# A change to a kernel

A Trainium2 kernel in raw Bass. Each change is traced through the code before it is run; then its result is given, and at the end why.

## The inputs

From the reference program:

~~~python
kernel_name = 'mk_adj_preln_d1_adj_r2_1bf779'
_drawn_inputs = setup_inputs
def setup_inputs(seed: int=0):
    np.random.seed(seed)
    _w = jnp.asarray
    def _rec_inputs():
        import jax
        import jax.numpy as jnp
        _gk = jax.random.key(seed)
        x = 0.0002141 + 1 * jax.random.normal(jax.random.fold_in(_gk, 1), (128, 64, 384), jnp.float32)
        _a = jax.random.bernoulli(jax.random.fold_in(_gk, 2), 0.125, (128, 64, 64))
        _a = jnp.logical_or(_a, jnp.swapaxes(_a, -1, -2))
        _a = jnp.logical_or(_a, jnp.eye(64, dtype=bool))
        adj = _a.astype(jnp.int32)
        return (x, adj)
    x, adj = _rec_inputs()
    def _L0_gnn_setup():
        import jax, jax.numpy as jnp
        import numpy as np
        B, S, HID, DEP, DS, NTYPES = (8, 128, 384, 64, 384, 45)
        NEG = -1000000000.0
        key = jax.random.key(seed)
        ks = jax.random.split(key, 10)
        sc = lambda fan_in: 1.0 / np.sqrt(fan_in)
        return {'h': jax.random.normal(ks[0], (B, S, HID), dtype=jnp.float32), 'dep_type_matrix': jax.random.randint(ks[1], (B, S, S), 0, NTYPES), 'dep_emb_table': jax.random.normal(ks[2], (NTYPES, DEP), dtype=jnp.float32), 'W1_w': jax.random.normal(ks[3], (HID + DEP, DS), dtype=jnp.float32) * sc(HID + DEP), 'W1_b': jnp.zeros((DS,), dtype=jnp.float32), 'W2_w': jax.random.normal(ks[4], (HID + DEP, DS), dtype=jnp.float32) * sc(HID + DEP), 'W2_b': jnp.zeros((DS,), dtype=jnp.float32), 'gcn_w': jax.random.normal(ks[5], (HID, HID), dtype=jnp.float32) * sc(HID), 'gcn_b': jnp.zeros((HID,), dtype=jnp.float32), 'Wo_w': jax.random.normal(ks[6], (DS, HID), dtype=jnp.float32) * sc(DS), 'Wo_b': jnp.zeros((HID,), dtype=jnp.float32)}
    _L0_gnn_all = _L0_gnn_setup()
    _L0_gnn_in = {k: v for k, v in _L0_gnn_all.items() if k in ('dep_emb_table', 'W1_w', 'W1_b', 'W2_w', 'W2_b', 'gcn_w', 'gcn_b', 'Wo_w', 'Wo_b')}
    del _L0_gnn_all
    return {'x': x, 'adj': adj, 'L0_gnn_dep_emb_table': _L0_gnn_in['dep_emb_table'], 'L0_gnn_W1_w': _L0_gnn_in['W1_w'], 'L0_gnn_W1_b': _L0_gnn_in['W1_b'], 'L0_gnn_W2_w': _L0_gnn_in['W2_w'], 'L0_gnn_W2_b': _L0_gnn_in['W2_b'], 'L0_gnn_gcn_w': _L0_gnn_in['gcn_w'], 'L0_gnn_gcn_b': _L0_gnn_in['gcn_b'], 'L0_gnn_Wo_w': _L0_gnn_in['Wo_w'], 'L0_gnn_Wo_b': _L0_gnn_in['Wo_b']}
def setup_inputs(seed=0):
    import zlib
    import numpy as np
    out = dict(_drawn_inputs(seed))
    spreads = {'L0_gnn_W1_b': (0.0, 0.1),
     'L0_gnn_W2_b': (0.0, 0.1),
     'L0_gnn_gcn_b': (0.0, 0.1),
     'L0_gnn_Wo_b': (0.0, 0.1)}
    factors = {}
    for name, (base, spread) in spreads.items():
        noise = np.random.default_rng([zlib.crc32(name.encode()), seed]).standard_normal(out[name].shape)
        drawn = base * np.exp(spread * noise) if base else spread * noise
        out[name] = jnp.asarray(drawn.astype(out[name].dtype))
    for name, factor in factors.items():
        out[name] = (out[name] * factor).astype(out[name].dtype)
    return out
~~~

## The kernel

This version passes the check below. Parts that the changes do not touch are left out, as marked.

~~~python
import concourse.bass as bass
from concourse import mybir
from contextlib import ExitStack
def gnn_layer_program(nc, x, adj, emb, W1, b1, W2, b2, gcn_w, gcn_b, Wo, bo, out):
    f32, f16, i32 = mybir.dt.float32, mybir.dt.float16, mybir.dt.int32
    ALU, ACT, AX = mybir.AluOpType, mybir.ActivationFunctionType, mybir.AxisListType
    P = 128
    GRAPHS, S, D = x.shape
    NT, DE = emb.shape
    DC = D // P
    KT = 4
    GT = P // S
    N = KT * P
    HALF = GRAPHS // GT // 2
    NSUP = GRAPHS * S // N
# ... lines 16 to 18 left out
    H_SCALE = 2.0 ** 10
    W_TOP = 2.0 ** 13
    PROJ = 2.0 ** -18
    A_SCALE = 2.0 ** 14
    Z_DOWN = 2.0 ** -14
    Y_SCALE = H_SCALE * PROJ
# ... lines 25 to 35 left out
    with ctx:
        def sb(name, shape, dt=f32):
            return ctx.enter_context(nc.sbuf_tensor(name, shape, dt))
        def sem(name):
# ... lines 40 to 46 stand in the diff
        bo_all = sb("bo_all", [P, 1, D])
        ident = sb("ident", [P, P])
        ident16 = sb("ident16", [P, P], f16)
        ones = sb("ones", [P, P])
        peak_part = sb("peak_part", [P, DC + 3])
# ... lines 52 to 62 left out
        scale = sb("scale", [P, 3])
# ... lines 64 to 73 left out
        gw_hi = sb("gw_hi", [P, DC, D + 1], f16)
        gw_lo = sb("gw_lo", [P, DC, D + 1], f16)
        wo_hi = sb("wo_hi", [P, DC, D], f16)
        wo_lo = sb("wo_lo", [P, DC, D], f16)
        x_all = sb("x_all", [P, NSUP, KT, D])
# ... lines 79 to 83 left out
        w1_raw, w2_raw, w1T = (x_all[:, NSUP - 4 + n, 0:DC, :] for n in range(3))
# ... lines 85 to 90 stand in the diff
        root_sq = sb("root_sq", [P, KT])[:, :]
# ... lines 92 to 96 left out
        ln_mul = sb("ln_mul", [P, KT])[:, :]
        ln_add = sb("ln_add", [P, KT])[:, :]
        h_tok = sb("h_tok", [P, KT, D])
        h_parts = sb("h_parts", [P, KT, 2, D], f16)
        hT = [sb(f"hT{b}", [P, KT * 2 * DC, P], f16) for b in range(2)]
        hT_parts = [t[:, :, :].rearrange("p (k n c) t -> p k n c t", k=KT, n=2) for t in hT]
        g_parts = sb("g_parts", [P, DC, KT * GT, 2, S], f16)
        hg_hi = sb("hg_hi", [P, KT, D], f16)
        hg_lo = sb("hg_lo", [P, KT, D], f16)
        hg_parts = sb("hg_parts", [P, KT, GT, D], f16)
        row_term = sb("row_term", [P, KT])
# ... lines 108 to 113 left out
        att_parts = sb("att_parts", [P, KT, 2, S], f16)
        attT_parts = sb("attT_parts", [P, KT, GT, S], f16)
        attT_hi = sb("attT_hi", [P, KT, GT, S], f16)
        z_hi = sb("z_hi", [P, DC, N], f16)
        z_lo = sb("z_lo", [P, DC, N], f16)
        norm_scratch = wider(NSUP - 7)
# ... lines 120 to 143 left out
        bank = [ctx.enter_context(nc.psum_tensor(f"bank{i}", [P, 512], f32)) for i in range(8)]
# ... lines 145 to 153 stand in the diff
        GCN_TOP, M_TOP, TYPE_TOP, WO_TOP = range(4)
        score_bank = bank[6][:, :].rearrange("p (k g j) -> p k g j", k=KT, g=GT)
        attT_bank = bank[7][:, :].bitcast(f16)[:, 0:N].rearrange("p (k g i) -> p k g i", k=KT, g=GT)
# ... lines 157 to 159 left out
        names = """score_copied summed masked hg_moved attT_copied attT_cleared ident16_made weighted
# ... lines 161 to 167 stand in the diff
            maxed exp_bias_ready exp_done inverted att_ready attT_done attT_high z_done z_copied z_high
# ... lines 169 to 172 left out
        (score_copied, summed, masked, hg_moved, attT_copied, attT_cleared, ident16_made, weighted,
# ... lines 174 to 180 stand in the diff
         scored, maxed, exp_bias_ready, exp_done, inverted, att_ready, attT_done, attT_high, z_done, z_copied,
# ... lines 182 to 186 left out
        LAST = NSUP - 1
# ... lines 188 to 194 stand in the diff
        @block.sync
        def _(sp):
            def load_x(s):
                sp.dma_start(x_all[:, s, :, :], x_rows[s, :, :, :]).then_inc(x1_loaded if s == 1 else x_loaded, 16)
            def store_out(s):
                sp.wait_ge(o_added, KT * (s + 1))
# ... lines 201 to 206 stand in the diff
            def move_hg(s):
# ... lines 208 to 218 stand in the diff
            sp.dma_start(gcn_raw[:, :, 0:D], gcn_w.rearrange("(c p) e -> p c e", p=P)).then_inc(gcn_loaded, 16)
# ... lines 220 to 249 left out
        def _(pool):
# ... lines 251 to 284 left out
            def main_coefficients(s):
# ... lines 286 to 295 stand in the diff
            pool.wait_ge(ident_made, 1)
            nc.gpsimd.tensor_copy(ident16[:, :], ident[:, :]).then_inc(ident16_made, 1)
# ... lines 298 to 321 left out
            def iteration(s, nxt=True, nxt2=True):
                if nxt:
                    token_low(s + 1)
                add_bias(s - 1)
                if nxt2:
                    main_coefficients(s + 2)
# ... lines 328 to 332 left out
            iteration(LAST, nxt=False, nxt2=False)
# ... lines 334 to 340 stand in the diff
            act.dma_start(w1_dep[0:DE, :], W1[D:D + DE, :]).then_inc(dep_loaded, 16)
            act.wait_ge(ones_made, 1)
            nc.scalar.activation(warm[:, :], ones[:, 0:1], ACT.Exp)
            def normalise(s, tiles=range(KT)):
                if tiles[0] == 0:
                    act.wait_ge(coef_ready, COEF_STEPS * (s + 1))
                    if isinstance(s, int) and s == 2:
                        act.wait_ge(early_t, 2)
# ... lines 349 to 358 stand in the diff
                    act.wait_ge(early_t, s)
                for k in tiles:
                    nc.scalar.activation(h_tok[:, k, :], x_all[:, s, k, :], ACT.Relu, bias=ln_add[:, k:k + 1],
                                         scale=ln_mul[:, k:k + 1]).then_inc(h_ready, 2)
            def early_high_part(s, c):
                act.wait_ge(early_t, s + 1)
                nc.scalar.activation(hT_parts[s][:, :, 0, c, :], early_bank[c], ACT.Relu).then_inc(early_high, 1)
            def gcn_high_part(c):
                act.wait_ge(weight_scales_ready, 1)
# ... lines 368 to 373 stand in the diff
                                     accum_out=peak_part[:, DC + 2:DC + 3]).then_inc(weight_peaks, 1)
            def g_high_part(s, c):
                act.wait_ge(g_done, DC * s + c + 1)
                if c == 0 and (not isinstance(s, int) or s >= 1):
                    act.wait_ge(s_done, s)
                nc.scalar.activation(g_parts[:, c, :, 0, :], g_bank[c], ACT.Identity,
                                     bias=pair_bias[:, c:c + 1], scale=PROJ).then_inc(g_high, 1)
            def g_whole(c):
                nc.scalar.activation(g_bank[c], g_bank[c], ACT.Identity,
                                     bias=pair_bias[:, c:c + 1], scale=PROJ).then_inc(g_copied, 1)
            def z_parts(s, c, z_bank):
                act.wait_ge(z_done, DC * s + c + 1)
                if c == 0 and (not isinstance(s, int) or s >= 1):
                    act.wait_ge(o_done, KT * s)
                nc.scalar.activation(z_hi[:, c, :], z_bank, ACT.Relu,
                                     bias=gcn_bias[:, c:c + 1], scale=Z_DOWN).then_inc(z_high, 1)
                nc.scalar.activation(z_bank, z_bank, ACT.Relu,
# ... lines 391 to 398 stand in the diff
                    act.wait_ge(adj_loaded, 16)
# ... lines 400 to 419 left out
            nc.scalar.activation(p_col[:, :], bank[6][:, DC:2 * DC], ACT.Copy).then_inc(q_copied, 1)
            m_copy(0)
            gcn_norm()
# ... lines 423 to 431 stand in the diff
            types_excess(0)
# ... lines 433 to 438 stand in the diff
                                     scale=scale[:, SC_M:SC_M + 1]).then_inc(m_high, 1)
            nc.scalar.activation(gw_hi[:, :, D], pair_vec[:, 1, :], ACT.Copy,
                                 scale=scale[:, SC_M:SC_M + 1]).then_inc(gw_high, 1)
# ... lines 442 to 457 left out
            def attention_out(s):
                act.wait_ge(attT_done, s)
                if not isinstance(s, int) or s >= 2:
# ... lines 461 to 485 stand in the diff
                        act.wait_ge(summed, GT * s + g)
# ... lines 487 to 510 stand in the diff
            iteration(LAST, nxt2=False)
# ... lines 512 to 515 left out
        def _(dve):
# ... lines 517 to 564 left out
            def magnitude(col, tensor, axis, counted):
                nc.vector.tensor_reduce(peak_part[:, col:col + 1], tensor, axis, ALU.max,
                                        apply_absolute_value=True).then_inc(counted, 1)
# ... lines 568 to 580 left out
            def low_part(low, raw, high, col):
                return nc.vector.scalar_tensor_tensor(low, raw, scale[:, col:col + 1], high,
                                                      ALU.mult, ALU.subtract)
            def hg_low_part(s, k):
# ... lines 585 to 604 stand in the diff
            scales(SC_GCN, SC_GCN + 1, 1)
            nc.vector.tensor_scalar(gcn_bias[:, :], gcn_raw[:, :, D], scale[:, SC_GCN:SC_GCN + 1], Y_SCALE,
                                    ALU.mult, ALU.mult).then_inc(weight_scales_ready, 1)
            statistics(1)
# ... lines 609 to 625 stand in the diff
            scales(SC_M, SC_M + 1, 6)
            dve.wait_ge(pairs_copied, 3)
# ... lines 628 to 650 left out
            def g_low_part(s, c):
                dve.wait_ge(g_copied, DC * s + c + 1)
                nc.vector.tensor_tensor(g_parts[:, c, :, 1, :], g_bank[c], g_parts[:, c, :, 0, :],
                                        ALU.subtract).then_inc(g_split, 1)
# ... lines 655 to 742 left out
            def z_low_part(s, c, z_bank):
                dve.wait_ge(z_copied, DC * s + c + 1)
                nc.vector.tensor_tensor(z_lo[:, c, :], z_bank, z_hi[:, c, :],
                                        ALU.subtract).then_inc(z_split, 1)
            def add_output(s, tiles):
                dve.wait_ge(x_biased, s + 1)
                for k in tiles:
                    dve.wait_ge(o_done, KT * s + k + 1)
                    nc.vector.scalar_tensor_tensor(x_all[:, s, k, :], bank[O_BANK[k]][:, 0:D],
                                                   out_scale[:, 0:1], x_all[:, s, k, :],
                                                   ALU.mult, ALU.add).then_inc(o_added, 1)
            def rows_and_low(s, k):
                dve.wait_ge(hg_high, KT * s + k + 1)
                nc.vector.tensor_scalar(row_term[:, k:k + 1], bank[HG_BANK[k]][:, D:D + 1], Y_SCALE,
                                        pq_scaled[:, 0:1], ALU.mult, ALU.add).then_inc(row_ready, 1)
                hg_low_part(s, k)
            def masked_scores(s):
# ... lines 760 to 796 left out
            def first_iteration():
# ... lines 798 to 800 left out
                dve.wait_ge(scale_step, 11)
                nc.vector.tensor_scalar(row_term[:, :], bank[7][:, 0:KT], Y_SCALE, pq_scaled[:, 0:1],
# ... lines 803 to 811 stand in the diff
# ... lines 812 to 819 left out
                for k in range(ACT_TILES, KT):
                    dve.wait_ge(coef_step, 19 + k - ACT_TILES)
                    nc.vector.tensor_scalar(h_parts[:, k, 0, :], h_tok[:, k, :], ln_mul[:, k:k + 1], None,
                                            ALU.mult).then_inc(coef_step, 1)
# ... lines 824 to 830 stand in the diff
                                        ALU.max).then_inc(scale_step, 1)
                scales(SC_WO, SC_WO + 1, 12)
                nc.vector.tensor_scalar(out_half[:, :], unscale[:, SC_GCN:SC_GCN + 1], 1.0 / Y_SCALE, None,
                                        ALU.mult).then_inc(wo_scale_ready, 1)
# ... lines 835 to 856 stand in the diff
                rows_and_low(s, DC)
                masked_scores(s)
                add_output(s - 1, range(2))
# ... lines 860 to 866 stand in the diff
            iteration(LAST, nxt2=False)
# ... lines 868 to 872 left out
        def _(pe):
# ... lines 874 to 883 left out
            def hg_read(tiles):
                pe.wait_ge(hg_split, tiles)
# ... lines 886 to 900 left out
            def peak_to_row(row, column, counted):
                nc.tensor.transpose(row, column, ident[:, :]).then_inc(counted, 1)
            def peak_to_all(wide, col, top, counted):
                pe.wait_ge(top, 1)
                nc.tensor.matmul(wide, ones[0:1, :], peak_one[0:1, col:col + 1], start=True,
                                 stop=True).then_inc(counted, 1)
# ... lines 907 to 922 left out
            for d in range(DC):
# ... lines 924 to 926 left out
                last.then_inc(m_done, 1)
# ... lines 928 to 945 stand in the diff
                        cols = slice(g * S, (g + 1) * S)
# ... lines 947 to 952 left out
            def g_chunk(c, half, before=None):
                split_product(bank[G_BANK[c]][:, :],
                              lambda d: (m_hi[:, d, c * P:(c + 1) * P], m_lo[:, d, c * P:(c + 1) * P]),
                              lambda d: (hT_parts[half][:, :, 0, d, :], hT_parts[half][:, :, 1, d, :]), before).then_inc(g_done, 1)
            pe.wait_ge(m_copied, DC)
            def chunk_ready(s):
                def wait(d):
# ... lines 960 to 963 left out
                    else:
# ... lines 965 to 978 stand in the diff
                hg_read(c + 1)
# ... lines 980 to 985 stand in the diff
# ... lines 986 to 1027 left out
            for k in range(KT):
                last = split_product(bank[7][:, k:k + 1],
                                     lambda d: (hT_parts[0][:, k, 0, d, :], hT_parts[0][:, k, 1, d, :]),
                                     lambda d: (gw_hi[:, d, D:D + 1], gw_lo[:, d, D:D + 1]))
# ... lines 1032 to 1111 stand in the diff
                    if k == DC:
                        hg_read(KT * s + DC)
# ... lines 1114 to 1119 stand in the diff
                    for k in range(KT):
                        if e == 0:
                            pe.wait_ge(o_added, KT * (LAST - 1) + k + 1)
# ... lines 1123 to 1126 left out
                pe.wait_ge(z_split, DC * (LAST + 1))
                for k in range(KT):
                    for e in range(DC):
# ... lines 1130 to 1142 stand in the diff
def kernel(**inputs):
# ... lines 1144 to 1158 left out
~~~

## The check

Each version is built for the chip and then run in the instruction-level simulator with its race detector on. The run must end, and the outputs must be finite and agree with the reference within bounds. A version can fail by a data race, a semaphore race, a deadlock, NaN or inf, wrong values, a read of memory that it has not written, or a refusal by the build. The simulator fills memory that was never written with NaN and refuses most reads of bytes that still belong to an earlier tile. The race detector takes semaphore waits and drains, with what follows from them, as order. Queue order serves between TensorE's matmuls and transposes, except in the row-tile case below; on another engine it does not order a compute instruction's write after an earlier compute instruction's read, whatever the distance. It also counts as data races, when nothing orders them, two engines on one PSUM bank and 32-partition quadrant, reads included; two matmuls from different row tiles of one tiling mode into one bank and quadrant; and two Pool instructions in which different Q7 cores both read or both write the same 16 partitions, the cores being counted from each operand's start partition. A wait on an engine's compute instruction covers its earlier compute instructions. Most reads of SBUF or PSUM bytes last written under another tensor's name are refused, padding included.

## Change 1, to the kernel above

~~~diff
--- before.py
+++ after.py
@@ -40,7 +40,7 @@
             return ctx.enter_context(nc.semaphore(name))
         e_col = sb("e_col", [DE + 1, 1])
         p_col = sb("p_col", [P, DC])
-        pq_part = sb("pq_part", [P, DC])
+        pair_row = sb("pair_row", [1, D + 1])
         pair_vec = sb("pair_vec", [P, 2, DC])
         pq_all = sb("pq_all", [P, 1])
         gcn_raw = sb("gcn_raw", [P, DC, D + 1])
@@ -85,6 +85,8 @@
         w1_dep, w2_dep = (x_all[0:DE + 1, NSUP - 4 + n, DC, :] for n in range(2))
         w2T, m_raw = wider(NSUP - 1), wider(NSUP - 5)
         wo_raw = x_all[:, NSUP - 10, 0:DC, :]
+        first_hg_hi, first_hg_lo = (x_all[:, NSUP - 4 + n, 0:2, :].bitcast(f16).rearrange("p a b -> p (a b)")
+                                    .rearrange("p (k d) -> p k d", k=KT) for n in range(2))
         stats6 = sb("stats6", [P, KT, 6])
         var_d = sb("var_d", [P, KT])[:, :]
         root = sb("root", [P, KT])[:, :]
@@ -145,9 +147,8 @@
         G_BANK, Z_BANK, HG_BANK, O_BANK = (0, 1, 2), (3, 4, 5), (0, 1, 2, 0), (3, 4, 5, 2)
         LAST_Z_BANK = (0, 1, 6)
         EARLY_BANK = (3, 4, 5)
-        FIRST_HG_BANK = (0, 1, 2, 4)
+        EARLY_HG_BANK = (0, 1, 2, 4)
         WARM_UP, KEEP_WARM = 10, 2
-        EARLY_WIDE = 2
         ACT_TILES = 2
         PAIRS, PAIR_PQ, ROW, WIDE, TYPE_ROW = slice(0, DC), DC, slice(P, 2 * P), 2 * P, slice(3 * P, 4 * P)
         WO_ROW, WO_WIDE, WO_BANK = slice(0, P), P, 6
@@ -161,7 +162,7 @@
             att_high w1_loaded w2_loaded dep_loaded gcn_loaded wo_loaded bo_loaded adj_loaded
             adj_rest_loaded gcn_b_loaded x_loaded x1_loaded ident_zeroed e_one e_loaded ident_made ones_made
             w_transposed w_copied pq_projected q_copied m_done m_copied weight_peaks m_peaks
-            gcn_row gcn_top gcn_wide m_norms m_row m_top m_wide type_row wo_row wo_top wo_wide wo_peak wo_scale_ready scale_step weight_scales_ready
+            gcn_row gcn_top gcn_wide m_norms peaks_cleared pair_row_done pair_row_copied h_shared m_row m_top m_wide type_row wo_row wo_top wo_wide wo_peak wo_scale_ready scale_step weight_scales_ready
             m_scale_ready m_high m_split gw_high gw_split gw_vector wo_high wo_split first_rows_done
             top_types top_read types_known early_t early_high early_low coef_step pairs_done pairs_copied consts_made bias_made stats_ready coef_ready h_ready h_split
             hT_landed g_done g_copied g_high g_split hg_done hg_high hg_split s_done scored
@@ -174,7 +175,7 @@
          att_high, w1_loaded, w2_loaded, dep_loaded, gcn_loaded, wo_loaded, bo_loaded, adj_loaded,
          adj_rest_loaded, gcn_b_loaded, x_loaded, x1_loaded, ident_zeroed, e_one, e_loaded, ident_made,
          ones_made, w_transposed, w_copied, pq_projected, q_copied, m_done, m_copied, weight_peaks, m_peaks,
-         gcn_row, gcn_top, gcn_wide, m_norms, m_row, m_top, m_wide, type_row, wo_row, wo_top, wo_wide, wo_peak, wo_scale_ready, scale_step, weight_scales_ready,
+         gcn_row, gcn_top, gcn_wide, m_norms, peaks_cleared, pair_row_done, pair_row_copied, h_shared, m_row, m_top, m_wide, type_row, wo_row, wo_top, wo_wide, wo_peak, wo_scale_ready, scale_step, weight_scales_ready,
          m_scale_ready, m_high, m_split, gw_high, gw_split, gw_vector, wo_high, wo_split, first_rows_done,
          top_types, top_read, types_known, early_t, early_high, early_low, coef_step, pairs_done, pairs_copied, consts_made, bias_made, stats_ready, coef_ready, h_ready, h_split,
          hT_landed, g_done, g_copied, g_high, g_split, hg_done, hg_high, hg_split, s_done,
@@ -188,7 +189,9 @@
         SC_M, SC_WO, SC_GCN = 0, 1, 2
         MOVES = 16 * 2 * GT
         def hg_banks(s):
-            return FIRST_HG_BANK if isinstance(s, int) and s == 0 else HG_BANK
+            return EARLY_HG_BANK if isinstance(s, int) and s < 2 else HG_BANK
+        def hg_pair(s):
+            return (first_hg_hi, first_hg_lo) if isinstance(s, int) and s == 0 else (hg_hi, hg_lo)
         def typed(eng):
             eng.wait_ge(types_known, 1)
             return eng.If(eng.value_load(has_types[0:1, 0:1], min_val=0, max_val=1))
@@ -201,6 +204,8 @@
                 sp.dma_start(out_rows[s, :, :, :], x_all[:, s, :, :]).then_inc(stored, 16)
             def transpose_h(s, half):
                 sp.wait_ge(h_split, s - 1)
+                if s == 2:
+                    sp.wait_ge(h_shared, KT - ACT_TILES)
                 sp.wait_ge(s_done, s - 1)
                 sp.dma_start_transpose(hT[half][:, :, :], h_parts[:, :, :, :].rearrange("p k n d -> p (k n d)"))\
                   .then_inc(hT_landed, 16)
@@ -208,11 +213,13 @@
                 sp.wait_ge(hg_split, KT * (s + 1))
                 if not isinstance(s, int) or s >= 1:
                     sp.wait_ge(z_done, DC * s)
+                high, low = hg_pair(s)
                 for g in range(GT):
                     rows = slice(g * S, (g + 1) * S)
-                    sp.dma_start(hg_parts[0:S, :, g, :], hg_lo[rows, :, :]).then_inc(hg_moved, 16)
-                    sp.dma_start(hg_parts[S:2 * S, :, g, :], hg_hi[rows, :, :]).then_inc(hg_moved, 16)
+                    sp.dma_start(hg_parts[0:S, :, g, :], low[rows, :, :]).then_inc(hg_moved, 16)
+                    sp.dma_start(hg_parts[S:2 * S, :, g, :], high[rows, :, :]).then_inc(hg_moved, 16)
             sp.dma_start(w1_raw, W1[0:D, :].rearrange("(c p) e -> p c e", p=P)).then_inc(w1_loaded, 16)
+            sp.dma_start(w2_raw, W2[0:D, :].rearrange("(c p) e -> p c e", p=P)).then_inc(w2_loaded, 16)
             sp.dma_start(w1_dep[DE:DE + 1, :], b1.rearrange("(o e) -> o e", o=1)).then_inc(dep_loaded, 16)
             sp.dma_start(w2_dep[DE:DE + 1, :], b2.rearrange("(o e) -> o e", o=1)).then_inc(dep_loaded, 16)
             load_x(0)
@@ -286,10 +293,13 @@
                 pool.wait_ge(stats_ready, s + 1)
                 if not isinstance(s, int) or s >= 1:
                     pool.wait_ge(h_ready, 2 * KT * s)
+                if isinstance(s, int) and s == 3:
+                    pool.wait_ge(h_shared, KT - ACT_TILES)
                 coefficients(s, stats6, ln_mul, ln_add, coef_ready)
             pool.dma_start(bo_all[:, 0, :], bo.partition_broadcast(P)).then_inc(bo_loaded, 16)
             for n, value in enumerate(const_values.values()):
                 nc.gpsimd.memset(const_all[:, n, :], value)
+            nc.gpsimd.memset(peak_part[:, :], 0.0).then_inc(peaks_cleared, 1)
             ins = nc.gpsimd.memset(minus_edge[:, :], -float(EDGE))
             ins.then_inc(consts_made, 1)
             pool.wait_ge(consts_made, 1)
@@ -334,7 +344,6 @@
             add_bias(LAST)
         @block.scalar
         def _(act):
-            act.dma_start(w2_raw, W2[0:D, :].rearrange("(c p) e -> p c e", p=P)).then_inc(w2_loaded, 16)
             act.wait_ge(e_one, 1)
             act.dma_start(e_col[0:DE, :], emb[EDGE, :].rearrange("(k o) -> k o", o=1)).then_inc(e_loaded, 16)
             act.dma_start(w2_dep[0:DE, :], W2[D:D + DE, :]).then_inc(dep_loaded, 16)
@@ -349,10 +358,11 @@
                     else:
                         act.wait_ge(h_split, s - 2)
                         act.wait_ge(hT_landed, 16 * (s - 2))
+                shared = isinstance(s, int) and s == 2
                 for k in tiles:
                     for to in (h_tok[:, k, :], h_parts[:, k, 0, :]):
                         nc.scalar.activation(to, x_all[:, s, k, :], ACT.Relu, bias=ln_add[:, k:k + 1],
-                                             scale=ln_mul[:, k:k + 1]).then_inc(h_ready, 1)
+                                             scale=ln_mul[:, k:k + 1]).then_inc(h_ready, KT // ACT_TILES if shared else 1)
             def early_normalise(s, tiles):
                 act.wait_ge(coef_ready, COEF_STEPS * (s + 1))
                 if s:
@@ -368,6 +378,7 @@
                 nc.scalar.activation(gw_hi[:, c, 0:D], gcn_raw[:, c, 0:D], ACT.Copy,
                                      scale=scale[:, SC_GCN:SC_GCN + 1]).then_inc(gw_high, 1)
             def gcn_norm():
+                act.wait_ge(peaks_cleared, 1)
                 act.wait_ge(gcn_loaded, 16)
                 act.wait_ge(gcn_b_loaded, 16)
                 nc.scalar.activation(norm_scratch, gcn_raw[:, :, :], ACT.Abs,
@@ -391,8 +402,13 @@
                                      bias=gcn_bias[:, c:c + 1], scale=Z_DOWN).then_inc(z_copied, 1)
             def hg_high_part(s, k):
                 act.wait_ge(hg_done, KT * s + k + 1)
-                nc.scalar.activation(hg_hi[:, k, :], bank[hg_banks(s)[k]][:, 0:D], ACT.Copy,
+                nc.scalar.activation(hg_pair(s)[0][:, k, :], bank[hg_banks(s)[k]][:, 0:D], ACT.Copy,
                                      scale=PROJ).then_inc(hg_high, 1)
+            def wo_norm():
+                act.wait_ge(wo_loaded, 16)
+                act.wait_ge(m_norms, DC + 1)
+                nc.scalar.activation(norm_scratch[:, :, 0:D], wo_raw[:, :, :], ACT.Abs,
+                                     accum_out=peak_part[:, DC + 1:DC + 2]).then_inc(wo_peak, 1)
             def types_excess(n):
                 if n == 0:
                     act.wait_ge(consts_made, 1)
@@ -423,9 +439,14 @@
             m_norm(0)
             m_copy(1)
             m_norm(1)
-            early_normalise(0, range(EARLY_WIDE, KT))
             m_copy(2)
             m_norm(2)
+            act.wait_ge(pair_row_done, 1)
+            nc.scalar.activation(pair_row[:, :], bank[7][0:1, 0:D + 1], ACT.Copy).then_inc(pair_row_copied, 1)
+            act.wait_ge(pair_row_copied, 1)
+            act.wait_ge(m_norms, DC)
+            nc.scalar.activation(norm_scratch[0:1, 0, 0:D], pair_row[:, 0:D], ACT.Abs,
+                                 accum_out=peak_part[0:1, DC:DC + 1]).then_inc(m_norms, 1)
             for c in range(DC):
                 gcn_high_part(c)
                 early_high_part(0, c)
@@ -433,6 +454,7 @@
             hg_high_part(0, 0)
             types_excess(1)
             hg_high_part(0, 1)
+            wo_norm()
             act.wait_ge(m_scale_ready, 1)
             for c in range(DC):
                 nc.scalar.activation(m_hi[:, c, :], m_raw[:, c, 0:D], ACT.Copy,
@@ -461,25 +483,7 @@
                     act.wait_ge(z_done, DC * (s - 1))
                 nc.scalar.activation(attT_parts[:, :, :, :], attT_bank[:, :, :, :],
                                      ACT.Copy).then_inc(attT_copied, 1)
-            def iteration(s, prev=True, prev2=True, nxt2=True):
-                if prev:
-                    for c in range(0 if prev2 else 1, DC):
-                        g_high_part(s, c)
-                        if c == 1 and prev2:
-                            attention_out(s)
-                        g_whole(c)
-                    if not prev2:
-                        attention_out(s)
-                        act.wait_ge(wo_scale_ready, 1)
-                        nc.scalar.activation(wo_hi[:, :, :], wo_raw[:, :, :], ACT.Copy,
-                                             scale=scale[:, SC_WO:SC_WO + 1]).then_inc(wo_high, 1)
-                        normalise(2, range(0, ACT_TILES))
-                    for c in range(DC):
-                        z_parts(s - 1, c, bank[Z_BANK[c]][:, :])
-                        if c == 0:
-                            act.wait_ge(z_done, DC * s)
-                        hg_high_part(s, c)
-                    hg_high_part(s, DC)
+            def move_scores(s):
                 act.wait_ge(s_done, s + 1)
                 for g in range(GT):
                     if g:
@@ -487,24 +491,55 @@
                     to, at = slice(g * S, (g + 1) * S), slice((1 - g) * S, (2 - g) * S)
                     nc.scalar.activation(score_moved[to, :, :], score_bank[at, :, g, :],
                                          ACT.Copy).then_inc(score_copied, 1)
-                if nxt2 and prev:
-                    normalise(s + 2, range(0, 2))
-                if not prev:
-                    act.wait_ge(wo_loaded, 16)
-                    act.wait_ge(m_norms, DC)
-                    nc.scalar.activation(norm_scratch[:, :, 0:D], wo_raw[:, :, :], ACT.Abs,
-                                         accum_out=peak_part[:, DC + 1:DC + 2]).then_inc(wo_peak, 1)
-                    g_high_part(1, 0)
-                    g_whole(0)
+            def exponentials(s):
                 act.wait_ge(exp_bias_ready, s + 1)
                 for k in range(KT):
                     nc.scalar.activation(scores[:, k, :], scores[:, k, :], ACT.Exp,
                                          bias=exp_bias[:, k:k + 1], scale=exp_scale[:, 0:1],
                                          accum_out=row_sum[:, k:k + 1]).then_inc(exp_done, 1)
-                if nxt2 and prev:
+            def second_round():
+                move_scores(0)
+                hg_high_part(1, 0)
+                normalise(2, range(0, 1))
+                hg_high_part(1, 1)
+                exponentials(0)
+                hg_high_part(1, 2)
+                normalise(2, range(1, ACT_TILES))
+                hg_high_part(1, 3)
+                g_high_part(1, 0)
+                g_whole(0)
+                act.wait_ge(wo_scale_ready, 1)
+                nc.scalar.activation(wo_hi[:, :, :], wo_raw[:, :, :], ACT.Copy,
+                                     scale=scale[:, SC_WO:SC_WO + 1]).then_inc(wo_high, 1)
+                g_high_part(1, 1)
+                attention_out(1)
+                g_whole(1)
+                g_high_part(1, 2)
+                g_whole(2)
+                for c in range(DC):
+                    z_parts(0, c, bank[Z_BANK[c]][:, :])
+                move_scores(1)
+                exponentials(1)
+                normalise(3)
+            def iteration(s, nxt2=True):
+                for c in range(DC):
+                    g_high_part(s, c)
+                    if c == 1:
+                        attention_out(s)
+                    g_whole(c)
+                for c in range(DC):
+                    z_parts(s - 1, c, bank[Z_BANK[c]][:, :])
+                    if c == 0:
+                        act.wait_ge(z_done, DC * s)
+                    hg_high_part(s, c)
+                hg_high_part(s, DC)
+                move_scores(s)
+                if nxt2:
+                    normalise(s + 2, range(0, 2))
+                exponentials(s)
+                if nxt2:
                     normalise(s + 2, range(2, KT))
-            iteration(0, prev=False, prev2=False)
-            iteration(1, prev2=False)
+            second_round()
             with act.Fori(2, LAST - 1) as s:
                 iteration(s)
             iteration(LAST - 1, nxt2=False)
@@ -585,20 +620,19 @@
                 dve.wait_ge(hg_high, KT * s + k + 1)
                 if not isinstance(s, int) or s >= 1:
                     dve.wait_ge(hg_moved, MOVES * s)
-                nc.vector.scalar_tensor_tensor(hg_lo[:, k, :], bank[hg_banks(s)[k]][:, 0:D], PROJ,
-                                               hg_hi[:, k, :], ALU.mult, ALU.subtract).then_inc(hg_split, 1)
+                high, low = hg_pair(s)
+                nc.vector.scalar_tensor_tensor(low[:, k, :], bank[hg_banks(s)[k]][:, 0:D], PROJ,
+                                               high[:, k, :], ALU.mult, ALU.subtract).then_inc(hg_split, 1)
             for c in range(DC):
                 dve.wait_ge(w_transposed, DC + c + 1)
                 nc.vector.tensor_copy(w2T[:, c, 0:D], bank[3 + c][:, 0:D]).then_inc(w_copied, 1)
             statistics(0)
             first_coefficients()
             dve.wait_ge(coef_ready, COEF_STEPS)
-            for k in range(EARLY_WIDE):
+            for k in range(KT):
                 nc.vector.tensor_scalar(h_tok[:, k, :], x_all[:, 0, k, :], ln_mul[:, k:k + 1], ln_add[:, k:k + 1],
                                         ALU.mult, ALU.add).then_inc(h_ready, 2)
             row_top(GCN_TOP, bank[6][0:1, ROW], gcn_row, gcn_top)
-            dve.wait_ge(q_copied, 2)
-            nc.vector.tensor_tensor(pq_part[:, :], w2T[:, :, D], p_col[:, :], ALU.mult).then_inc(q_copied, 1)
             dve.wait_ge(gcn_wide, 1)
             nc.vector.tensor_scalar(peak[:, SC_GCN:SC_GCN + 1], bank[6][:, WIDE:WIDE + 1], TINY, None,
                                     ALU.max).then_inc(scale_step, 1)
@@ -609,17 +643,14 @@
             for c in range(DC):
                 gcn_low_part(c)
                 early_low_part(0, c)
-            dve.wait_ge(pairs_done, 1)
-            nc.vector.tensor_copy(pair_vec[:, 0, :], bank[7][:, PAIRS]).then_inc(pairs_copied, 1)
-            nc.vector.tensor_copy(pq_all[:, :], bank[7][:, PAIR_PQ:PAIR_PQ + 1]).then_inc(pairs_copied, 1)
-            dve.wait_ge(pairs_copied, 1)
-            magnitude(DC, pair_vec[:, 0, :], AX.X, m_peaks)
-            dve.wait_ge(m_norms, DC)
-            dve.wait_ge(m_peaks, 1)
+            dve.wait_ge(m_norms, DC + 1)
             nc.vector.tensor_reduce(peak_row[:, :], peak_part[:, 0:DC + 1], AX.X, ALU.max).then_inc(m_peaks, 1)
             dve.wait_ge(m_copied, DC)
             nc.vector.tensor_copy(pair_vec[:, 1, :], m_raw[:, :, D]).then_inc(pairs_copied, 1)
             row_top(M_TOP, bank[7][0:1, ROW], m_row, m_top)
+            dve.wait_ge(pairs_done, 1)
+            nc.vector.tensor_copy(pair_vec[:, 0, :], bank[6][:, PAIRS]).then_inc(pairs_copied, 1)
+            nc.vector.tensor_copy(pq_all[:, :], bank[6][:, PAIR_PQ:PAIR_PQ + 1]).then_inc(pairs_copied, 1)
             dve.wait_ge(m_wide, 1)
             nc.vector.tensor_scalar(peak[:, SC_M:SC_M + 1], bank[7][:, WIDE:WIDE + 1], TINY, None,
                                     ALU.max).then_inc(scale_step, 1)
@@ -803,9 +834,27 @@
                                         ALU.mult, ALU.add).then_inc(row_ready, KT)
                 dve.wait_ge(bias_made, 2)
                 masked_scores(0)
-                g_low_part(1, 0)
+                rows_and_low(1, 0)
+                rows_and_low(1, 1)
                 row_top(WO_TOP, bank[WO_BANK][0:1, WO_ROW], wo_row, wo_top)
                 attention(0, prev=False)
+                rows_and_low(1, 2)
+                output_scale()
+                rows_and_low(1, 3)
+                shared_normalise(2)
+                g_low_part(1, 0)
+                g_low_part(1, 1)
+                attention_high(1, prev2=False)
+                dve.wait_ge(wo_high, 1)
+                low_part(wo_lo[:, :, :], wo_raw[:, :, :], wo_hi[:, :, :], SC_WO).then_inc(wo_split, 1)
+                g_low_part(1, 2)
+                for c in range(DC):
+                    z_low_part(0, c, bank[Z_BANK[c]][:, :])
+                statistics(3)
+                masked_scores(1)
+                add_output(0, range(2))
+                attention(1)
+                add_output(0, range(2, KT))
             def shared_normalise(s):
                 dve.wait_ge(coef_ready, COEF_STEPS * (s + 1))
                 nc.vector.tensor_tensor(first["sum"], stats6[:, :, 1], stats6[:, :, 4], ALU.add).then_inc(coef_step, 1)
@@ -824,7 +873,7 @@
                 for k in range(ACT_TILES, KT):
                     dve.wait_ge(coef_step, 19 + k - ACT_TILES + KT - ACT_TILES)
                     nc.vector.scalar_tensor_tensor(h_parts[:, k, 1, :], h_tok[:, k, :], ln_mul[:, k:k + 1],
-                                                   h_parts[:, k, 0, :], ALU.mult, ALU.subtract).then_inc(h_ready, 2)
+                                                   h_parts[:, k, 0, :], ALU.mult, ALU.subtract).then_inc(h_shared, 1)
             def output_scale():
                 dve.wait_ge(wo_wide, 1)
                 nc.vector.tensor_scalar(peak[:, SC_WO:SC_WO + 1], bank[WO_BANK][:, WO_WIDE:WO_WIDE + 1], TINY, None,
@@ -835,22 +884,13 @@
                 dve.wait_ge(wo_scale_ready, 1)
                 nc.vector.tensor_scalar(out_scale[:, :], out_half[:, :], unscale[:, SC_WO:SC_WO + 1], None,
                                         ALU.mult).then_inc(scale_step, 1)
-            def iteration(s, prev2=True, nxt2=True):
-                if prev2:
-                    g_low_part(s, 0)
-                    attention_high(s)
+            def iteration(s, nxt2=True):
+                g_low_part(s, 0)
+                attention_high(s)
                 g_low_part(s, 1)
-                if not prev2:
-                    output_scale()
                 g_low_part(s, 2)
-                if not prev2:
-                    attention_high(s, prev2)
-                    shared_normalise(2)
                 if nxt2:
                     statistics(s + 2)
-                if not prev2:
-                    dve.wait_ge(wo_high, 1)
-                    low_part(wo_lo[:, :, :], wo_raw[:, :, :], wo_hi[:, :, :], SC_WO).then_inc(wo_split, 1)
                 for c in range(DC):
                     z_low_part(s - 1, c, bank[Z_BANK[c]][:, :])
                     rows_and_low(s, c)
@@ -860,7 +900,6 @@
                 attention(s)
                 add_output(s - 1, range(2, KT))
             first_iteration()
-            iteration(1, prev2=False)
             with dve.Fori(2, LAST - 1) as s:
                 iteration(s)
             iteration(LAST - 1, nxt2=False)
@@ -928,18 +967,12 @@
                 if d == 1:
                     pe.wait_ge(weight_peaks, 1)
                     peak_to_row(bank[6][0:1, ROW], peak_part[:, DC + 2:DC + 3], gcn_row)
-            for e in range(DC):
-                for c in range(DC):
-                    nc.tensor.matmul(bank[7][:, e:e + 1], w2T[:, c, e * P:(e + 1) * P], p_col[:, c:c + 1],
-                                     start=(c == 0), stop=(c == DC - 1))
-                if e == 1:
-                    peak_to_all(bank[6][:, WIDE:WIDE + 1], GCN_TOP, gcn_top, gcn_wide)
+            peak_to_all(bank[6][:, WIDE:WIDE + 1], GCN_TOP, gcn_top, gcn_wide)
+            for c in range(DC):
+                last = nc.tensor.matmul(bank[7][0:1, 0:D + 1], p_col[:, c:c + 1], w2T[:, c, :],
+                                        start=(c == 0), stop=(c == DC - 1))
+            last.then_inc(pair_row_done, 1)
             early_transposes(0)
-            pe.wait_ge(q_copied, 3)
-            for c in range(DC):
-                last = nc.tensor.matmul(bank[7][:, PAIR_PQ:PAIR_PQ + 1], ones[:, :], pq_part[:, c:c + 1],
-                                        start=(c == 0), stop=(c == DC - 1))
-            last.then_inc(pairs_done, 1)
             def scores_of(s, half):
                 for k in range(KT):
                     for g in range(GT):
@@ -965,14 +998,19 @@
                         pe.wait_ge(hT_landed, 16 * (s - 1))
                 return wait
             for k in range(KT):
-                split_product(bank[FIRST_HG_BANK[k]][:, 0:D],
+                split_product(bank[EARLY_HG_BANK[k]][:, 0:D],
                               lambda d: (hT_parts[0][:, k, 0, d, :], hT_parts[0][:, k, 1, d, :]),
                               lambda d: (gw_hi[:, d, 0:D], gw_lo[:, d, 0:D]),
                               chunk_ready(0) if k == 0 else None).then_inc(hg_done, 1)
                 if k == 0:
-                    pe.wait_ge(m_peaks, 2)
-                    pe.wait_ge(pairs_copied, 3)
+                    pe.wait_ge(m_peaks, 1)
+                    pe.wait_ge(pair_row_copied, 1)
                     peak_to_row(bank[7][0:1, ROW], peak_row[:, :], m_row)
+                    for c in range(DC):
+                        nc.tensor.matmul(bank[6][:, c:c + 1], pair_row[0:1, c * P:(c + 1) * P], ones[0:1, 0:1],
+                                         start=True, stop=True)
+                    nc.tensor.matmul(bank[6][:, PAIR_PQ:PAIR_PQ + 1], ones[0:1, :], pair_row[0:1, D:D + 1],
+                                     start=True, stop=True).then_inc(pairs_done, 1)
                 if k == 1:
                     peak_to_all(bank[7][:, WIDE:WIDE + 1], M_TOP, m_top, m_wide)
             for c in range(DC):
@@ -980,6 +1018,7 @@
                 g_chunk(c, 0, (lambda d: pe.wait_ge(m_split, d + 1)) if c == 0 else None)
                 if c == 1:
                     pe.wait_ge(top_read, 3)
+                    pe.wait_ge(pairs_copied, 3)
                     peak_to_row(bank[6][0:1, TYPE_ROW], top_row[:, :], type_row)
             hg_read(KT)
             with typed(pe):
@@ -1032,80 +1071,45 @@
             last.then_inc(first_rows_done, 1)
             pe.wait_ge(g_split, DC)
             scores_of(0, 0)
-            def iteration(s, half, prev2=True, cur=True):
-                def transposed_attention():
-                    pe.wait_ge(att_ready, s)
-                    if prev2:
-                        pe.wait_ge(attT_high, GT * (s - 1))
-                        pe.wait_ge(attT_copied, s - 1)
-                    else:
-                        pe.wait_ge(ident16_made, 1)
+            def transposed_attention(s):
+                pe.wait_ge(att_ready, s)
+                if not isinstance(s, int) or s >= 2:
+                    pe.wait_ge(attT_high, GT * (s - 1))
+                    pe.wait_ge(attT_copied, s - 1)
+                else:
+                    pe.wait_ge(ident16_made, 1)
+                for k in range(KT):
+                    last = nc.tensor.transpose(attT_bank[:, k, :, :], att_parts[:, k, :, :], ident16[:, :])
+                last.then_inc(attT_done, 1)
+            def hg_tile(s, k, half):
+                split_product(bank[hg_banks(s)[k]][:, 0:D + 1],
+                              lambda d: (hT_parts[half][:, k, 0, d, :], hT_parts[half][:, k, 1, d, :]),
+                              lambda d: (gw_hi[:, d, :], gw_lo[:, d, :]),
+                              chunk_ready(1) if isinstance(s, int) and s == 1 and k == 0 else None).then_inc(hg_done, 1)
+            def aggregation(s, z_bank):
+                pe.wait_ge(attT_high, GT * s)
+                pe.wait_ge(attT_copied, s)
+                hg_read(KT * s)
+                pe.wait_ge(hg_moved, MOVES * s)
+                high = hg_pair(s - 1)[0]
+                for c in range(DC):
+                    if not isinstance(s, int) or 2 <= s <= LAST:
+                        pe.wait_ge(o_added, KT * (s - 2) + c + 1)
+                    if isinstance(s, int) and s == 1 and c == 1:
+                        hg_read(2 * KT)
+                    if isinstance(s, int) and s > LAST and c == 2:
+                        pe.wait_ge(score_copied, GT * NSUP)
+                        pe.wait_ge(summed, GT * NSUP)
                     for k in range(KT):
-                        last = nc.tensor.transpose(attT_bank[:, k, :, :], att_parts[:, k, :, :], ident16[:, :])
-                    last.then_inc(attT_done, 1)
-                def hg_tile(k):
-                    if k < DC:
-                        pe.wait_ge(g_split, DC * s + k + 1)
-                    else:
-                        hg_read(KT * s + 1)
-                    split_product(bank[HG_BANK[k]][:, 0:D + 1],
-                                  lambda d: (hT_parts[half][:, k, 0, d, :], hT_parts[half][:, k, 1, d, :]),
-                                  lambda d: (gw_hi[:, d, :], gw_lo[:, d, :])).then_inc(hg_done, 1)
-                def aggregation():
-                    pe.wait_ge(attT_high, GT * s)
-                    pe.wait_ge(attT_copied, s)
-                    hg_read(KT * s)
-                    pe.wait_ge(hg_moved, MOVES * s)
-                    z_bank = Z_BANK if cur else LAST_Z_BANK
-                    for c in range(DC):
-                        if prev2 and cur:
-                            pe.wait_ge(o_added, KT * (s - 2) + c + 1)
-                        if not cur and c == 2:
-                            pe.wait_ge(score_copied, GT * NSUP)
-                            pe.wait_ge(summed, GT * NSUP)
-                        for k in range(KT):
-                            cols = slice(c * P, (c + 1) * P)
-                            nc.tensor.matmul(bank[z_bank[c]][:, k * P:(k + 1) * P], hg_hi[:, k, cols],
-                                             attT_hi[:, k, :, :], start=True, stop=False)
-                            for g in range(GT):
-                                at = k * P + g * S
-                                last = nc.tensor.matmul(bank[z_bank[c]][:, at:at + S], hg_parts[:, k, g, cols],
-                                                        attT_parts[:, k, g, :], start=False, stop=(g == GT - 1))
-                        last.then_inc(z_done, 1)
-                if not cur:
-                    transposed_attention()
-                    aggregation()
-                    return
-                for c in range(DC):
-                    if c == 0:
-                        hg_read(KT * s)
-                    if c == DC - 1 and prev2:
-                        pe.wait_ge(o_added, KT * (s - 1))
-                    g_chunk(c, half, chunk_ready(s) if c == 0 else None)
-                    if c == 1 and prev2:
-                        transposed_attention()
-                    if c == 1 and not prev2:
-                        pe.wait_ge(score_copied, GT)
-                        pe.wait_ge(summed, GT)
-                        pe.wait_ge(wo_peak, 1)
-                        peak_to_row(bank[WO_BANK][0:1, WO_ROW], peak_part[:, DC + 1:DC + 2], wo_row)
-                if not prev2:
-                    peak_to_all(bank[WO_BANK][:, WO_WIDE:WO_WIDE + 1], WO_TOP, wo_top, wo_wide)
-                hg_tile(0)
-                if not prev2:
-                    transposed_attention()
-                    hg_tile(1)
-                aggregation()
-                for k in range(1 if prev2 else 2, KT):
-                    hg_tile(k)
-                pe.wait_ge(g_split, DC * (s + 1))
-                pe.wait_ge(score_copied, GT * s)
-                pe.wait_ge(summed, GT * s)
-                if not prev2:
-                    pe.wait_ge(wo_scale_ready, 1)
-                scores_of(s, half)
-                if not prev2:
-                    pe.wait_ge(wo_split, 1)
+                        cols = slice(c * P, (c + 1) * P)
+                        nc.tensor.matmul(bank[z_bank[c]][:, k * P:(k + 1) * P], high[:, k, cols],
+                                         attT_hi[:, k, :, :], start=True, stop=False)
+                        for g in range(GT):
+                            at = k * P + g * S
+                            last = nc.tensor.matmul(bank[z_bank[c]][:, at:at + S], hg_parts[:, k, g, cols],
+                                                    attT_parts[:, k, g, :], start=False, stop=(g == GT - 1))
+                    last.then_inc(z_done, 1)
+            def output(s):
                 pe.wait_ge(z_split, DC * s)
                 for k in range(KT):
                     rows = slice(k * P, (k + 1) * P)
@@ -1114,6 +1118,49 @@
                     split_product(bank[O_BANK[k]][:, 0:D],
                                   lambda e: (z_hi[:, e, rows], z_lo[:, e, rows]),
                                   lambda e: (wo_hi[:, e, :], wo_lo[:, e, :])).then_inc(o_done, 1)
+            def second_round():
+                for k in range(KT):
+                    hg_tile(1, k, 1)
+                    if k == 1:
+                        pe.wait_ge(score_copied, GT)
+                        pe.wait_ge(summed, GT)
+                        pe.wait_ge(wo_peak, 1)
+                        peak_to_row(bank[WO_BANK][0:1, WO_ROW], peak_part[:, DC + 1:DC + 2], wo_row)
+                    if k == 2:
+                        peak_to_all(bank[WO_BANK][:, WO_WIDE:WO_WIDE + 1], WO_TOP, wo_top, wo_wide)
+                for c in range(DC):
+                    hg_read(KT + c + 1)
+                    g_chunk(c, 1)
+                    if c == 1:
+                        transposed_attention(1)
+                aggregation(1, Z_BANK)
+                pe.wait_ge(g_split, DC * 2)
+                pe.wait_ge(wo_scale_ready, 1)
+                scores_of(1, 1)
+                pe.wait_ge(wo_split, 1)
+                output(1)
+            def iteration(s, half):
+                for c in range(DC):
+                    if c == 0:
+                        hg_read(KT * s)
+                    if c == DC - 1:
+                        pe.wait_ge(o_added, KT * (s - 1))
+                    g_chunk(c, half, chunk_ready(s) if c == 0 else None)
+                    if c == 1:
+                        transposed_attention(s)
+                for k in range(KT):
+                    if k < DC:
+                        pe.wait_ge(g_split, DC * s + k + 1)
+                    else:
+                        hg_read(KT * s + 1)
+                    hg_tile(s, k, half)
+                    if k == 0:
+                        aggregation(s, Z_BANK)
+                pe.wait_ge(g_split, DC * (s + 1))
+                pe.wait_ge(score_copied, GT * s)
+                pe.wait_ge(summed, GT * s)
+                scores_of(s, half)
+                output(s)
             def last_output():
                 for e in range(DC):
                     pe.wait_ge(z_high, DC * LAST + e + 1)
@@ -1130,13 +1177,14 @@
                         last = nc.tensor.matmul(bank[O_BANK[k]][:, 0:D], z_lo[:, e, k * P:(k + 1) * P],
                                                 wo_hi[:, e, :], start=False, stop=(e == DC - 1))
                     last.then_inc(o_done, 1)
-            iteration(1, 1, prev2=False)
+            second_round()
             with pe.Fori(1, LAST // 2) as pair:
                 iteration(2 * pair, 0)
                 iteration(2 * pair + 1, 1)
             iteration(LAST - 1, 0)
             iteration(LAST, 1)
-            iteration(LAST + 1, 0, cur=False)
+            transposed_attention(LAST + 1)
+            aggregation(LAST + 1, LAST_Z_BANK)
             last_output()
 _INS = ['x', 'adj', 'L0_gnn_dep_emb_table', 'L0_gnn_W1_w', 'L0_gnn_W1_b', 'L0_gnn_W2_w', 'L0_gnn_W2_b',
         'L0_gnn_gcn_w', 'L0_gnn_gcn_b', 'L0_gnn_Wo_w', 'L0_gnn_Wo_b']
~~~

### Trace

1. Hunks in diff order.
 - `pq_part` becomes `pair_row` [1, 385]. `first_hg_hi/lo` are f16 views of `x_all` slots 12 and 13, tiles 0:2 (NSUP = 128*64/512 = 16).
 - `EARLY_HG_BANK` (0,1,2,4) serves s<2. New semaphores: `peaks_cleared`, `pair_row_done`, `pair_row_copied`, `h_shared`.
 - SP: `transpose_h(2)` waits `h_shared`, `move_hg` uses `hg_pair`, and the w2 load moves from ACT to SP. Pool: a wait in `main_coefficients(3)` and a memset of `peak_part`.
 - ACT: new `h_ready` steps, `wo_norm` moved earlier, the pair row copied and summed, and `second_round` replaces iterations 0 and 1.
 - DVE: four early `h_tok` tiles, the pair copies from bank 6, and a longer `first_iteration`.
 - PE: pair row into bank 7, pair columns into bank 6, then `second_round`, `aggregation`, `hg_tile`, `output`.

2. Size and legality of the views. Two tiles of 384 fp32 are 3072 bytes, which is 1536 f16 = 4*384, so the rearrange fits k=KT. The w1_dep and w2_dep rows use tile 3 (DC), so they are not touched. w1_raw and w2_raw are overlaid; `hg_high_part(0,0)` waits `hg_done`, which PE raises after its weight transposes, so the old reads are finished. All of these bytes carry the name x_all.

3. Do x loads into slots 12 and 13 overwrite these views too soon? `aggregation(1)` reads `hg_pair(0)[0]`, and `move_hg(0)` reads both. PE waits `hg_moved, MOVES * s` before `z_done` 3, and `move_hg(1)` waits `z_done` 3 on SP, so any load queued after it is ordered. The position of the load calls is left out, so this rests on no printed fault.

4. Pair row. PE writes `bank[7][0:1, 0:D + 1]`: K=128, M=1, N=385, 1540 bytes, inside one bank. `w2T[:, c, :]` has 385 columns, and column D yields sum p*q, which replaces `pq_part`. Does removing `q_copied` 3 lose an order? The old `p_col` matmuls stood ahead of that wait, so they never relied on it; their own wait is in the left-out lines. ACT copies after `pair_row_done`, and the next PE write to bank 7 follows `pe.wait_ge(pair_row_copied, 1)`.

5. Bank 6 pair columns. Each matmul takes a slice of `pair_row[0:1, ...]` and one of `ones[0:1, ...]`, K=1, out [128,1], `start=True, stop=True`. Each group ends at once, so the clearing of bits by later groups, which the Trainium skill's PSUM page describes, loses nothing. The earlier DVE read of the GCN wide column precedes `weight_scales_ready`, which gates the gw parts the hg product uses. The next PE write to bank 6 follows the added `pairs_copied` 3. DVE produces that from `pair_vec[:,1]`, `pair_vec[:,0]` and `pq_all`, three increments.

6. Peaks. Column DC is now written on partition 0 only; is the rest unwritten when `peak_part[:, 0:DC + 1]` is reduced? The Pool memset covers [P, DC+3], and ACT waits `peaks_cleared` in `gcn_norm`, ahead of every `m_norm`. DVE waits `m_norms, DC + 1`, 4 increments. The sum of magnitudes bounds the old maximum, so no f16 overflow arises.

7. Scratch order. The pair-row Abs waits `m_norms` 3 and `wo_norm` waits 4, so each overwrite of `norm_scratch` is ordered. `wo_norm` now stands before `m_scale_ready`; the place of the Wo load on its queue is left out.

8. `h_ready` counts. Round 0: DVE 4*2 = 8. Round 2: ACT 2 tiles * 2 ops * 2 = 8, and DVE raises `h_shared` by 2. The total after round 2 is 24 = 2*KT*3, as Pool's wait for s=3 needs, with `h_shared` 2 beside it. Could `token_low(2)` see an intermediate value too soon? After tile 0's first op the count is 18. A wait for the full 24 is safe; the line is left out.

9. `h_tok` tiles 2,3 are written by `shared_normalise(2)`. PE must have transposed round 1 first: DVE has waited `hg_high` 8, raised after `hg_done` 8, and PE issued those products after the early transposes. `normalise(3)` waits `hT_landed` 16, and that transpose waited `h_shared`.

10. Second round, PE against DVE and ACT.
 - PE hg tiles (1,0..3) go to banks 0,1,2,4. Banks 0 to 2 were read by `g_low_part(0,*)`, closed by `pe.wait_ge(g_split, DC)`; bank 4 by the waits of `chunk_ready(1)` in tile (1,0).
 - ACT: move_scores(0), hg_high(1,0), normalise tile 0, hg_high(1,1), exponentials(0). DVE: masked_scores(0), rows 0 and 1, row_top, attention(0). Each DVE wait names an earlier ACT item, or work of PE (`s_done`, `wo_row`), SP (`hg_moved`) or DVE itself, and `exp_bias_ready` 1 comes from masked_scores(0).
 - PE's `wo_peak` was raised earlier. `wo_wide` follows tile 2 and feeds `output_scale`, which feeds ACT's `wo_high`, then DVE's `wo_split`. No cycle shows.
 - `g_chunk(c,1)` waits `hg_read` 5,6,7, freeing bank c. `aggregation(1)` reaches bank 4 after `hg_read(2 * KT)` = 8.

11. DVE `hg_low_part(1,0)` still waits `hg_moved` MOVES, now ahead of `shared_normalise(2)`. Had SP queued `transpose_h(2)` before `move_hg(0)`, a cycle would close through `h_shared`. The queue order is left out.

12. `rows_and_low(1, 0)` writes `row_term[:, 0:1]` directly after `masked_scores(0)`, which presumably reads it. Its wait before that write, `hg_high` 5, comes from ACT work behind `move_scores(0)`, which waits `summed` 1. The order therefore rests on `summed` 1 being raised after that read, or on a wait inside `masked_scores` after it; its body is left out, and so is the reader. This is the sharpest open spot.

13. Later trips. At s=2, `hg_pair(1)` is (hg_hi, hg_lo); `hg_high_part(2,0)` follows `z_done` 6, and DVE's low part waits `hg_moved` 2*MOVES. A middle trip has symbolic s, so HG_BANK and `o_added, KT * (s - 2) + c + 1` apply. At LAST+1, the test `2 <= s <= LAST` is false and c==2 waits for `score_copied` and `summed`, as the old code did. `output(1)`'s bank 2 is freed by `g_split` 6.

14. `shared_normalise` and `output_scale` are defined before the call `first_iteration()`, so the names resolve.

15. Weighing: the printed lines show no certain fault. Open risks are a data race on `row_term` (step 12), the load order into slots 12 and 13, and an SP queue cycle. The riskiest new access is the `first_hg_hi` overlay; for any load after `move_hg(1)`, its `sp.wait_ge(z_done, DC * s)` closes it. The forecast is a pass, with a data race next.

Verdict before the run: it passes the check (chance of passing: 60 in 100).

### Result

The version failed with a data race.

~~~text
PsumBankConflict: PSUM bank conflict (core 0): DVE READ(bank0) and the earlier PE WRITE(bank0) both use PSUM bank 0, partitions 0-31, and nothing orders them: the earlier instruction is PE instruction #277 and engine DVE is only synchronized with PE instructions through #268.
Prior Instruction I-2392 :  PE Matmult out=[dt.float32@bank0_set:[[512, 128], [1, 512]]] in=[dt.float16@hT1_set+256:[[3072, 128], [768, 4], [1, 128]], dt.float16@m_lo_set+768:[[1152, 128], [1, 128]]] start_tensor_calc=False stop_tensor_calc=True tile_size=(128, 128) tile_position=(0, 0)  update:S[g_done]++1
Current Instruction I-1518 : DVE TensorScalarPtr wait:S[hg_high]>=8 out=[dt.float32@row_term_set+3:[[4, 128], [1, 1]]] in=[dt.float32@bank0_set+384:[[512, 128], [1, 1]], 0.00390625, dt.float32@pq_scaled_set:[[1, 128], [1, 1]]] op0=AluOpType.mult reverse0=False op1=AluOpType.add reverse1=False apply_transpose=False is_tensor_scalar_addr=False is_scalar_tensor_tensor=False is_tensor_tensor_scan=False negate_second_output=False  update:S[row_ready]++1
~~~

## Trying a fix

The DVE read carries `hg_high` >= 8, writes `row_term_set+3` and reads `bank0_set+384`: it is `rows_and_low(1, 3)`, 8 being KT*1+3+1, taking column D from `bank[HG_BANK[k]]`, with `HG_BANK[3]` = 0. The change makes `hg_tile(1, 3, 1)` write through `hg_banks(1)`, so that product lies in bank 4. Bank 0 is already released by `hg_read(KT + c + 1)` at c=0, after `hg_split` 5, to `g_chunk(0, 1)`, the PE write #277 with `hT1` and `g_done`. `hg_high` 8 covers only the hg products before it. A wait would still leave the wrong row sum, so the reader has to follow the writer's bank. `hg_high_part` and `hg_low_part` already use `hg_banks(s)`; this is the only printed reader left on `HG_BANK`.

~~~diff
--- before.py
+++ after.py
@@ -785,5 +785,5 @@
             def rows_and_low(s, k):
                 dve.wait_ge(hg_high, KT * s + k + 1)
-                nc.vector.tensor_scalar(row_term[:, k:k + 1], bank[HG_BANK[k]][:, D:D + 1], Y_SCALE,
+                nc.vector.tensor_scalar(row_term[:, k:k + 1], bank[hg_banks(s)[k]][:, D:D + 1], Y_SCALE,
                                         pq_scaled[:, 0:1], ALU.mult, ALU.add).then_inc(row_ready, 1)
                 hg_low_part(s, k)
~~~

The row term of tile 3 now comes from bank 4, whose writer `hg_high` 8 covers; `aggregation(1)` overwrites that bank only after `hg_read(2 * KT)`, raised by DVE behind this read. Tiles 0 to 2 and all rounds from 2 on keep their banks, and no count moves. What remains is the wait in `token_low(2)`, the loads into slots 12 and 13, and the later rounds. A pass is likelier than not. Chance of passing: 77 in 100.

The patched version passed the check.

The pass confirms that the repointed read cures the fault; no order is added and no part of the change is given up. The listed risks, the loads into slots 12 and 13 and `token_low(2)` among them, showed no failure in this run, though the lines that would settle those two are left out, so only the run speaks for them. The patched version was not run on a chip.

## Why change 1 failed

The rule is the check's: two engines on one PSUM bank and 32-partition quadrant need an order between them. The Trainium skill's PSUM page reports that colliding readers mostly get wrong data. Before the change, round 1 used `HG_BANK` for writer and reader alike, and round 0 took its rows from `bank[7][:, 0:KT]`. In the failing version a chip is harmed with or without a collision, since in round 1 bank 0 then never holds tile 3's row term (not run).

The trace in hindsight. Step 10 went wrong. It lists "PE hg tiles (1,0..3) go to banks 0,1,2,4" and checks when each bank is free for the writer, then closes the DVE side with "Each DVE wait names an earlier ACT item". It never set the bank that `rows_and_low` reads beside the writer's, though that body is printed.

The step's "freeing bank c" is false for c = 0 in the failing version: DVE has passed `rows_and_low(1, 0)`, which is enough for PE's wait, while `rows_and_low(1, 3)` has still to read bank 0.

Step 12 visited the same function but looked only at the write of `row_term`. The order suspected there is unchanged in the patched version, which passes the check, so it is not a race that the check finds. Step 15's "the printed lines show no certain fault" was false: the wrong bank is certain on every schedule.

To carry over. When a change widens the rounds for which a bank table applies, list every read and write indexed by the old table, and compare the bank numbers tile by tile for the newly covered round.
